# A change to a kernel

A Trainium2 kernel in Tile for eight cores. Each change is traced through the code before it is run; then its result is given, and at the end why.

## The inputs

From the reference program:

~~~python
kernel_name = 'mk_metaformer_d1_conv_nchw128_057886'
~~~

The reference program's inputs, by name, type and shape, before any split over the cores:

~~~text
x: bfloat16 [4, 128, 128, 128]
L0_conv_ln0_g: bfloat16 [128]
L0_conv_ln0_b: bfloat16 [128]
L0_conv_ln1_g: bfloat16 [128]
L0_conv_ln1_b: bfloat16 [128]
L0_conv_ln2_g: bfloat16 [128]
L0_conv_ln2_b: bfloat16 [128]
L0_conv_W_out: bfloat16 [128, 128]
L0_conv_W_whiten: bfloat16 [128, 128]
L0_conv_W_key: bfloat16 [512, 128]
L0_conv_W_recep: bfloat16 [128, 128]
L0_conv_W_value: bfloat16 [128, 512]
L0_ffn_W: bfloat16 [128, 128]
L0_ffn_V: bfloat16 [128, 128]
L0_ffn_gamma: bfloat16 [128]
L0_ffn_beta: bfloat16 [128]
~~~

## The kernel

This version passes the check below.

~~~python
import concourse.tile as tile
from concourse import mybir, bass
from concourse.libnrt import PhysicalAddress, get_dma_mask_from_physical
A = mybir.AluOpType
AF = mybir.ActivationFunctionType
ET = mybir.EngineType
BF = mybir.dt.bfloat16
F32 = mybir.dt.float32
I32 = mybir.dt.int32
C = 128
T = 16384
TOK = 8192
SIZES = [1024, 2048, 2048, 2048, 1024]
NS = len(SIZES)
AT = [sum(SIZES[:i]) for i in range(NS)]
TL = 1024
SUB = 16
W = 6
HW = 8
KAPPA = 1.25
WAVES = [(256, 2, 1), (1536, 4, 3)] + [(1024, 4, 2)] * 6 + [(256, 4, 1)]
PIECES = [(w, n // k) for w, (n, _, k) in enumerate(WAVES) for _ in range(k)]
SLOTS = 2
def input_shard_spec():
    return {}
class Buf:
    def __init__(self, pool=None, phys=None, ready=0.0):
        self.pool, self.phys, self.ready = pool, phys, ready
        self.writers, self.readers, self.left = [], [], 0
class Task:
    pass
EARLY = 4.57
PRI = {'41': 0.9, 'P0': 17.1, 'B4': -5.4, 'B2': -14.6, 'C4': -30.4, 'D2': -7.5, '40': 3.7, 'P3': -71.1, 'a1': -49.6, 'P4': 21.2, '12': -1.6, '42': 3.6, '11': -59.3, '14': 26.0, 'D3': -4.4, 'P2': 11.7, 'B0': -5.6, 'P1': -40.1, 'D4': 6.3, 'a2': 3.4, '43': 116.1, 'a4': 1.7, 'A1': 1.5, 'B1': 27.4, '13': -7.0, 'D1': 2.2, 'A0': -2.2, 'A3': 2.0, 'C2': 42.3, 'D0': 12.8, '44': 11.4}
FILL = 0.7
TICK, COLD = 3.413, 1.62
MAGIC = float(0x5F3759DF)
MAGIC1, KR = float(0x5F201000), -0.703125
BIAS = {"v": 1.16, "s": 0.98, "g": 0.4}
LAT = {"p": 0.22, "v": 0.17, "s": 0.2, "g": 0.2, "d": 0.95, "q": 0.3}
class Sched:
    def __init__(self):
        self.tasks, self.pools, self.tag, self.rank = [], {}, "P", 0
    def pool(self, name, tiles):
        self.pools[name] = [[t, 0.0] for t in tiles]
    def op(self, engs, fn, r=(), w=(), part=False, lag=0.0, thin=False):
        t = Task()
        t.lag, t.thin = lag, thin
        t.tag, t.rank, t.key = self.tag, self.rank, f"{self.tag[0]}{self.rank}"
        t.engs, t.fn, t.deps, t.bufs = engs, fn, set(), list(dict.fromkeys([*r, *w]))
        t.ready = max([b.ready for b in t.bufs], default=0.0)
        for b in r:
            t.deps.update(b.writers)
        for b in w:
            if not part:
                t.deps.update(b.writers)
                t.deps.update(b.readers)
                b.writers, b.readers = [], []
            b.writers.append(t)
        for b in r:
            b.readers.append(t)
        for b in t.bufs:
            b.left += 1
        t.deps.discard(t)
        self.tasks.append(t)
        return t
    def run(self):
        succ = {t: [] for t in self.tasks}
        for t in self.tasks:
            for d in t.deps:
                succ[d].append(t)
        for t in reversed(self.tasks):
            e, c = min(t.engs.items(), key=lambda x: x[1])
            t.bl = c + max([0.0] + [LAT[e] + s.bl for s in succ[t]])
            t.wait = len(t.deps)
        free = dict.fromkeys("pvsgqd", 0.0)
        free["p"] = 7.0
        cols = {0: 4000.0, 1: 4000.0}
        def cost(e, c, at):
            if e == "p" and cols.get(int(at / TICK) - 1, 0.0) < 3060:
                return c * COLD
            return c * BIAS.get(e, 1.0)
        def streamed(at, end, n):
            while at < end:
                k = int(at / TICK + 1e-6)
                to = min(end, (k + 1) * TICK)
                cols[k] = cols.get(k, 0.0) + n * (to - at)
                at = to
        live = [t for t in self.tasks if not t.wait]
        order = []
        while live:
            cand = []
            for t in live:
                at = t.ready
                new = [b for b in t.bufs if b.pool and b.phys is None]
                spots = [min((x[1] for x in self.pools[b.pool] if x[1] is not None), default=None) for b in new]
                if None in spots:
                    continue
                at = max([at, *spots])
                e, c = min(t.engs.items(), key=lambda x: max(at, free[x[0]]) + cost(x[0], x[1], max(at, free[x[0]])))
                cand.append((max(at, free[e]), e, c, t))
            assert cand, [(t.fn, [b.pool for b in t.bufs if b.pool and b.phys is None]) for t in live][:20]
            first = min(cand, key=lambda x: x[0])
            near = [x for x in cand if x[1] == first[1] and x[0] <= first[0] + 0.15]
            at, e, c, t = max(near, key=lambda x: x[3].bl - EARLY * x[3].rank + PRI.get(x[3].key, 0.0))
            if e == "p":
                gap, c = at - free["p"], cost(e, c, at)
                t.fill = max(0, int((gap - 0.15) * FILL / (0.066 if c < t.engs[e] * 1.1 else 0.107)))
                if t.fill:
                    streamed(free["p"], at, t.fill * 128 / gap)
                if not t.thin:
                    streamed(at, at + c, 1947 * t.engs[e] / c)
            t.at, t.eng, t.end = at, e, at + c
            free[e] = t.end
            for b in t.bufs:
                if b.pool and b.phys is None:
                    spot = min((x for x in self.pools[b.pool] if x[1] is not None), key=lambda x: x[1])
                    b.phys, b.spot, spot[1] = spot[0], spot, None
            for b in t.bufs:
                b.left -= 1
                b.ends = max(getattr(b, "ends", 0.0), t.end)
                if b.pool and not b.left:
                    b.spot[1] = b.ends + 0.2
            live.remove(t)
            order.append(t)
            for s in succ[t]:
                s.ready = max(s.ready, t.end + s.lag + (LAT[e] if s.engs.keys() != {e} or e in "vd" else 0.03))
                s.wait -= 1
                if not s.wait:
                    live.append(s)
        assert len(order) == len(self.tasks)
        self.busy = {e: sum(t.end - t.at for t in order if t.eng == e) for e in free}
        self.span = max(t.end for t in order)
        return sorted(order, key=lambda t: t.at)
def _peer(arm, r):
    base = arm.logical - arm.logical % 8
    for pnc in range(8):
        pa = PhysicalAddress.from_rid_pnc(arm.pa.rid, pnc, arm.node_id_4)
        if pa.to_logical() == base + r:
            return pa
    raise AssertionError("no such rank")
def kernel(tc, ins, outs):
    nc = tc.nc
    v, s, g, pe, sp = nc.vector, nc.scalar, nc.gpsimd, nc.tensor, nc.sync
    PS = bass.MemoryType.PSUM
    out = outs[0].rearrange("b c h w -> b c (h w)")
    x = ins["x"].rearrange("b c h w -> b c (h w)")
    s.preload_act_table_set("silu_and_others")
    pid_sp = sp.partition_id()
    pid_v = v.partition_id()
    with tc.sbuf_pool(name="const", bufs=1) as cp, tc.sbuf_pool(name="keep", bufs=1) as kp:
        NB = TOK // TL
        xall = kp.tile([128, TOK], BF, name="xall")
        xb = [xall[:, i * TL:(i + 1) * TL] for i in range(NB)]
        for i in range(NB):
            src = x[bass.ds(pid_sp // 2, 1), :, bass.ds((pid_sp % 2) * TOK + i * TL, TL)]
            sp.dma_start(out=xb[i], in_=src.squeeze(0))
        ub = kp.tile([128, HW + TOK], BF, name="ub")
        def colvec(name, q, keep=None):
            t16 = cp.tile([128, 1], BF, name=name + "_h")
            q.dma_start(out=t16[:], in_=ins[name].rearrange("(p a) -> p a", a=1))
            t = cp.tile([128, 1], F32, name=name + "_f")
            v.tensor_copy(t[:], t16[:])
            if keep is not None:
                keep[name[8:]] = t16
            return t
        g0, b0 = [colvec("L0_conv_" + k, s) for k in ("ln0_g", "ln0_b")]
        mhalf = cp.tile([128, 16], F32, name="mhalf")
        v.memset(mhalf[:], -0.5)
        warm = cp.tile([128, 128], BF, name="warm")
        v.memset(warm[:], 0.0)
        ident = cp.tile([128, 128], F32, name="ident")
        v.memset(ident[:], 1.0)
        g.affine_select(out=ident[:], in_=ident[:], pattern=[[-1, 128]], compare_op=A.is_equal, fill=0.0, base=0, channel_multiplier=1)
        identh = cp.tile([128, 128], BF, name="identh")
        v.tensor_copy(identh[:], ident[:])
        cm = cp.tile([128, 128], F32, name="cm")
        v.tensor_scalar(cm[:], ident[:], -1.0 / C, None, A.add)
        ones = cp.tile([128, 1], BF, name="ones")
        v.memset(ones[:], 1.0 / C)
        id38 = cp.tile([128, 128], F32, name="id38")
        v.tensor_scalar(id38[:], ident[:], KR, None, A.mult)
        id38h = cp.tile([128, 128], BF, name="id38h")
        v.tensor_copy(id38h[:], id38[:])
        mask8 = cp.tile([128, 8], F32, name="mask8")
        v.memset(mask8[:], 0.0)
        for r in (1, 3, 5, 7):
            v.memset(mask8[:, r:r + 1], 1.0)
        msk = cp.tile([128, 1], F32, name="msk")
        v.tensor_copy(msk[:], mask8[:, bass.ds(pid_v, 1)])
        m1 = cp.tile([128, 128], BF, name="m1")
        g0t = cp.tile([128, 128], BF, name="g0t")
        wot = cp.tile([128, 128], BF, name="wot")
        wk = cp.tile([128, 512], BF, name="wk")
        wr = cp.tile([128, 128], BF, name="wr")
        wv = cp.tile([128, 4, 128], BF, name="wv")
        wu = cp.tile([128, 128], BF, name="wu")
        wcn = cp.tile([128, 128], F32, name="wcn")
        vt = cp.tile([128, 128], BF, name="vt")
        c1 = cp.tile([128, 1], F32, name="c1")
        b02 = cp.tile([128, 1], F32, name="b02")
        bk = cp.tile([128, 4], F32, name="bk")
        br = cp.tile([128, 1], F32, name="br")
        gabs = cp.tile([128, 128], F32, name="gabs")
        gsum = cp.tile([128, 1], F32, name="gsum")
        flag = cp.tile([1, 2], F32, name="flag")
        vec = {}
        pay = kp.tile([128, 8], F32, name="pay")
        every = kp.tile([128, 8, 8], F32, name="every")
        ENG = {"p": pe, "v": v, "s": s, "g": g, "d": sp}
        with tc.sbuf_pool(name="big", bufs=1) as bp, tc.tile_pool(name="pb", bufs=1, space=PS) as pb:
            half_ = {}
            def ld(key, ap, shape):
                vec[key] = bp.tile(shape, BF, name="w_" + key)
                g.dma_start(out=vec[key][:], in_=ap)
            for k in ("ln1_g", "ln1_b"):
                vec[k] = colvec("L0_conv_" + k, g)
            ld("wo", ins["L0_conv_W_out"][:, :], [128, 128])
            ld("wk", ins["L0_conv_W_key"].rearrange("(a p) c -> p a c", p=128), [128, 4, 128])
            ld("ww", ins["L0_conv_W_whiten"][:, :], [128, 128])
            for k in ("ln2_g", "ln2_b"):
                vec[k] = colvec("L0_conv_" + k, g, half_)
            ld("wr", ins["L0_conv_W_recep"][:, :], [128, 128])
            ld("wv", ins["L0_conv_W_value"][:, :], [128, 512])
            ld("wf", ins["L0_ffn_W"][:, :], [128, 128])
            ld("v", ins["L0_ffn_V"][:, :], [128, 128])
            vec["gam"], vec["bet"] = colvec("L0_ffn_gamma", g), colvec("L0_ffn_beta", g)
            b2h = half_["ln2_b"]
            S = Sched()
            gam8 = cp.tile([128, 1], F32, name="gam8")
            v.tensor_scalar(gam8[:], vec["gam"][:], 8 ** 0.5, None, A.mult)
            half = kp.tile([128, max(n // ll for n, ll, _ in WAVES)], BF, name="half")
            v.memset(half[:], 0.5)
            def pool(name, n, shape, dt, p=bp):
                S.pool(name, [p.tile(shape, dt, name=f"{name}{i}") for i in range(n)])
            pool("ps", 3, [128, TL], F32, pb)
            banks = [pb.tile([128, 512], F32, name=f"bank{i}") for i in range(2)]
            spare = banks[1][:, 384:512]
            def keep_busy(n):
                for _ in range(n):
                    pe.matmul(spare, warm[:], warm[:], start=True, stop=True)
            S.pool("rows", [k[:, h * 192:h * 192 + 192] for k in banks for h in range(2)])
            pool("sq", 6, [128, TL], BF)
            pool("xa", 3, [128, TL], BF)
            pool("sl", 3, [128, TL], BF)
            pool("z", 3, [128, TL], BF)
            pool("th", 3, [128, TL], BF)
            pool("rkv", 2, [128, TL], BF)
            pool("kk", 3, [128, 4, TL], BF)
            pool("bc2", 3, [128, 2, SUB * 128], BF)
            pool("bc1", 3, [128, SUB * 128], BF)
            pool("yb", 6, [48, 128], BF)
            pool("y3", 6, [128, 48], F32)
            pool("yh", 6, [128, 32], BF)
            pool("sm", 24, [128, 16], F32)
            pool("wf32", 7, [128, 512], BF)
            def fixed(tile, ready=0.0):
                return Buf(phys=tile, ready=ready)
            X = [fixed(xb[b], 6.6 + 0.85 * b + 1.0) for b in range(NB)]
            U = [fixed(ub[:, HW + b * TL: HW + (b + 1) * TL]) for b in range(NB)]
            bnt = bp.tile([128, TOK // 512, 6], F32, name="bns")
            BN = [fixed(bnt[:, 2 * b:2 * b + 2, :]) for b in range(NB)]
            XS = [fixed(bp.tile([128, TL], BF, name=f"xs{b}")) for b in range(NB)]
            T0 = [fixed(bp.tile([128, TL], BF, name=f"t0{b}")) for b in range(NB)]
            R0 = 7.0
            G0, B0 = fixed(g0, R0), fixed(b0, R0)
            CM, ID, IDH, ID38, ONES = [fixed(a, R0) for a in (cm, ident, identh, id38, ones)]
            LD = {k: fixed(vec[k], at) for k, at in dict(ln1_g=12., ln1_b=12., wo=12., wk=13., ww=14., ln2_g=15., ln2_b=15.,
                                                         wr=15., wv=15., wf=16., v=16.).items()}
            m1f = cp.tile([128, 128], F32, name="m1f")
            rhs2 = cp.tile([128, 2], BF, name="rhs2")
            mc = cp.tile([128, 1], F32, name="mc")
            sel = cp.tile([48, 16, 128], BF, name="sel")
            v.memset(rhs2[:], 1.0 / C)
            on = bp.tile([128, 128], F32, name="on")
            v.memset(on[:], 1.0 / C)
            c2 = bp.tile([128, 1], F32, name="c2")
            cmh = bp.tile([128, 128], BF, name="cmh")
            v.tensor_copy(cmh[:], cm[:])
            a0 = bp.tile([128, 128], F32, name="a0")
            crow = bp.tile([48, 128], BF, name="crow")
            M1, M1F, C1, RHS2, MC, SEL, G0T, B02, WOT, WK, WR, WV, WU, WCN, VT, BK, BR, ON, C2, A0, CROW = [
                fixed(a) for a in (m1, m1f, c1, rhs2, mc, sel, g0t, b02, wot, wk, wr, wv, wu, wcn, vt, bk, br, on, c2, a0, crow)]
            def mm(out, pairs, n, cost=0.3):
                return out, pairs, n, cost
            def matmul1(lb, rb, n, lhsT=None, rhs=None, cost=0.3):
                o = Buf("ps")
                S.op({"p": cost}, lambda e: e.matmul(o.phys[:, 0:n], lhsT or lb.phys[:], rhs or rb.phys[:], start=True, stop=True), [lb, rb], [o])
                return o
            def ev(dst, src, n, cost=0.3, scale=1.0, view=None):
                S.op({"s": cost}, lambda e: e.activation(view if view is not None else dst.phys[:, 0:n], src.phys[:, 0:n], AF.Identity, scale=scale), [src], [dst])
            def prep1():
                S.op({"v": 0.2}, lambda e: e.tensor_scalar(a0[:], cm[:], g0[:], None, A.mult), [CM, G0], [A0])
                p = matmul1(CM, A0, 128)
                ev(M1, p, 128)
                S.op({"v": 0.2}, lambda e: e.tensor_copy(m1f[:], p.phys[:, 0:128]), [p], [M1F])
                q = matmul1(CM, B0, 1)
                S.op({"v": 0.1}, lambda e: e.tensor_copy(c1[:], q.phys[:, 0:1]), [q], [C1])
                w = matmul1(M1F, C1, 1)
                S.op({"v": 0.1}, lambda e: e.tensor_scalar(rhs2[:, 1:2], w.phys[:, 0:1], 1.0 / C, None, A.mult), [w], [RHS2])
                S.op({"v": 0.1}, lambda e: e.tensor_tensor(c2[:], c1[:], c1[:], A.mult), [C1], [C2])
                o = matmul1(ON, C2, 1)
                S.op({"v": 0.1}, lambda e: e.tensor_scalar(mc[:], o.phys[:, 0:1], 1e-5, None, A.add), [o], [MC])
                cr = matmul1(C1, ID, 128, lhsT=c1[:].to_broadcast([128, 128]))
                S.op({"s": 0.2}, lambda e: e.activation(crow[32:48, :], cr.phys[32:48, 0:128], AF.Identity), [cr], [CROW])
                S.op({"v": 2.2, "g": 4.2}, lambda e: e.tensor_tensor(sel[32:48], crow[32:48].unsqueeze(1).to_broadcast([16, 16, 128]),
                                                           identh[32:48, 32:48].unsqueeze(2).to_broadcast([16, 16, 128]), A.mult), [CROW, IDH], [SEL])
                d = matmul1(A0, ID, 128)
                ev(G0T, d, 128, scale=2.0)
                S.op({"v": 0.1}, lambda e: e.tensor_scalar(b02[:], b0[:], 2.0, None, A.mult), [B0], [B02])
                ev(WOT, matmul1(LD["wo"], IDH, 128, cost=0.15), 128, scale=2.0)
            def transpose4(src, get):
                o = Buf("ps")
                def fn(e):
                    for a in range(4):
                        e.matmul(o.phys[:, a * 128:(a + 1) * 128], get(a), identh[:], start=True, stop=True)
                S.op({"p": 0.5}, fn, [src, IDH], [o])
                return o
            def prep3():
                def big(n=512):
                    return Buf("wf32")
                wkt, ww, pk, wrt, pr = big(), LD["ww"], big(), big(), big()
                ev(wkt, transpose4(LD["wk"], lambda a: vec["wk"][:, a, :]), 512, 0.5)
                p = Buf("ps")
                S.op({"p": 0.3}, lambda e: e.matmul(p.phys[:, 0:512], ww.phys[:], wkt.phys[:], start=True, stop=True), [ww, wkt], [p])
                ev(pk, p, 512, 0.5)
                ev(wrt, matmul1(LD["wr"], IDH, 128, cost=0.15), 128)
                p2 = Buf("ps")
                S.op({"p": 0.15}, lambda e: e.matmul(p2.phys[:, 0:128], ww.phys[:], wrt.phys[:, 0:128], start=True, stop=True), [ww, wrt], [p2])
                ev(pr, p2, 128)
                p3 = Buf("ps")
                def bias(e):
                    for a in range(4):
                        e.matmul(p3.phys[:, a:a + 1], pk.phys[:, a * 128:(a + 1) * 128], b2h[:], start=True, stop=True)
                    e.matmul(p3.phys[:, 4:5], pr.phys[:, 0:128], b2h[:], start=True, stop=True)
                S.op({"p": 0.4}, bias, [pk, pr, LD["ln2_b"]], [p3])
                ev(BK, p3, 4)
                S.op({"s": 0.1}, lambda e: e.activation(br[:], p3.phys[:, 4:5], AF.Identity, scale=0.5), [p3], [BR])
                pk2, pr2 = big(), big()
                S.op({"s": 0.65}, lambda e: e.activation(pk2.phys[:], pk.phys[:], AF.Identity, scale=vec["ln2_g"][:]), [pk, LD["ln2_g"]], [pk2])
                S.op({"s": 0.3}, lambda e: e.activation(pr2.phys[:, 0:128], pr.phys[:, 0:128], AF.Identity, scale=vec["ln2_g"][:]), [pr, LD["ln2_g"]], [pr2])
                p4, p5 = Buf("ps"), Buf("ps")
                S.op({"p": 0.3}, lambda e: e.matmul(p4.phys[:, 0:512], cmh[:], pk2.phys[:], start=True, stop=True), [CM, pk2], [p4])
                ev(WK, p4, 512, 0.5)
                S.op({"p": 0.15}, lambda e: e.matmul(p5.phys[:, 0:128], cmh[:], pr2.phys[:, 0:128], start=True, stop=True), [CM, pr2], [p5])
                ev(WR, p5, 128)
                ev(WV, transpose4(LD["wv"], lambda a: vec["wv"][:, a * 128:(a + 1) * 128]), 512, 0.5, view=wv[:].rearrange("p a c -> p (a c)"))
            def prep4():
                wft = Buf("wf32")
                ev(wft, matmul1(LD["wf"], IDH, 128, cost=0.15), 128)
                for dst, swap in ((WU, 0), (WCN, 1)):
                    p = Buf("ps")
                    S.op({"p": 0.15}, lambda e, p=p, swap=swap: e.matmul(p.phys[:, 0:128], wft.phys[:, 0:128] if swap else cmh[:],
                                                                       cmh[:] if swap else wft.phys[:, 0:128], start=True, stop=True), [CM, wft], [p])
                    ev(dst, p, 128)
                ev(VT, matmul1(LD["v"], IDH, 128, cost=0.15), 128)
                gram = matmul1(LD["v"], LD["v"], 128, cost=0.15)
                GA, GS, FL = fixed(gabs), fixed(gsum), fixed(flag)
                S.op({"s": 0.3}, lambda e: e.activation(gabs[:], gram.phys[:, 0:128], AF.Abs, accum_out=gsum[:]), [gram], [GA, GS])
                gt = matmul1(GS, ID, 128, lhsT=gsum[:].to_broadcast([128, 128]))
                S.op({"v": 0.2}, lambda e: e.tensor_reduce(flag[:, 0:1], gt.phys[0:1, 0:128], axis=mybir.AxisListType.X, op=A.max), [gt], [FL])
                S.op({"v": 0.1}, lambda e: e.tensor_scalar(flag[:, 1:2].bitcast(I32), flag[:, 0:1], KAPPA, None, A.is_le), [FL], [FL])
            def stats(rp, col, srcb, j0, two=False):
                def fn(e):
                    for q in range(TL // 128):
                        c = col + j0 + q
                        src = srcb.phys[:, q * 128:(q + 1) * 128]
                        if two:
                            e.matmul(rp.phys[:, c:c + 17:16], src, rhs2[:], start=True, stop=True)
                        else:
                            e.matmul(rp.phys[:, c:c + 1], src, ones[:], start=True, stop=True)
                S.op({"p": 0.25}, fn, [srcb, RHS2 if two else ONES], [rp], part=True, thin=True)
            def small(cost, f, r):
                o = Buf("sm")
                S.op({"v": cost}, lambda e: f(o.phys), r, [o])
                return o
            def rsqrt(vv, n, y, at):
                Y = lambda: y.phys[:, at:at + n]
                h = small(0.08, lambda o: v.tensor_scalar(o[:, 0:n].bitcast(I32), vv.phys[:, 0:n].bitcast(I32), 1, None, A.logical_shift_right), [vv])
                g_ = small(0.08, lambda o: v.tensor_scalar(o[:, 0:n].bitcast(I32), h.phys[:, 0:n].bitcast(I32), -1.0, MAGIC1, A.mult, A.add), [h])
                a = small(0.08, lambda o: v.tensor_tensor(o[:, 0:n], g_.phys[:, 0:n], g_.phys[:, 0:n], A.mult), [g_])
                w = small(0.08, lambda o: v.tensor_tensor(o[:, 0:n], a.phys[:, 0:n], vv.phys[:, 0:n], A.mult), [a, vv])
                S.op({"v": 0.08}, lambda e: e.scalar_tensor_tensor(Y(), w.phys[:, 0:n], 2.391, g_.phys[:, 0:n], op0=A.subtract, op1=A.mult), [w, g_], [y], part=True)
            def variance(rp, E, n, k, eps):
                m2 = Buf("sm")
                S.op({"s": 0.17}, lambda e: e.activation(m2.phys[:, 0:n], rp.phys[:, 0:n], AF.Square, scale=k ** 0.5), [rp], [m2])
                d = small(0.09, lambda o: v.scalar_tensor_tensor(o[:, 0:n], rp.phys[:, E:E + n], k, m2.phys[:, 0:n], op0=A.mult, op1=A.subtract), [rp, m2])
                return small(0.08, lambda o: v.tensor_scalar(o[:, 0:n], d.phys[:, 0:n], 0.0, eps, A.max, A.add), [d])
            def transposed(rp, y, rows):
                S.op({"p": 0.3}, lambda e: e.matmul(rp.phys[0:rows, 64:192], y.phys[:, 0:rows], id38[:], start=True, stop=True), [y, ID38], [rp], part=True)
                yb = Buf("yb")
                S.op({"s": 0.18}, lambda e: e.activation(yb.phys[0:rows, :], rp.phys[0:rows, 64:192], AF.Identity), [rp], [yb])
                return yb
            nst = [0]
            def to_all(yb, n, k):
                nst[0] += 1
                dr = nc.dram_tensor(f"rows{nst[0]}", [16 * k, 128], BF)
                D, bc = Buf(), Buf(f"bc{k}")
                S.op({"s": 0.45}, lambda e: e.dma_start(out=dr[:, :], in_=yb.phys[0:16 * k, :]), [yb], [D])
                src = dr[:, :].rearrange("(k q) t -> k (q t)", k=k)[:, 0:n * 128].unsqueeze(0).broadcast_to([128, k, n * 128])
                S.op({"d": 1.56 * k * n / 16}, lambda e: e.dma_start(out=bc.phys[:, :, 0:n * 128] if k > 1 else bc.phys[:, 0:n * 128].unsqueeze(1), in_=src),
                     [D], [bc], lag=2.7)
                return bc
            def spread(yh, j0, dst):
                o = Buf("ps")
                def fn(e):
                    for q in range(TL // 128):
                        e.matmul(o.phys[:, q * 128:(q + 1) * 128], yh.phys[:, j0 + q:j0 + q + 1].to_broadcast([128, 128]), id38h[:], start=True, stop=True)
                S.op({"p": 0.6}, fn, [yh], [o, dst] if dst.pool else [o], part=True)
                return o
            def scaled(dst, src, how, t, k=0):
                kind, b, n = how
                if kind == "fast":
                    o = spread(b, 16 * k + t * TL // 128, dst)
                    S.op({"v": 1.15}, lambda e: e.tensor_tensor(dst.phys[:], src.phys[:], o.phys[:], A.mult), [src, o], [dst])
                else:
                    def fn(e):
                        bc = b.phys[:, k, t * TL:(t + 1) * TL] if kind == 2 else b.phys[:, t * TL:(t + 1) * TL]
                        e.tensor_tensor(dst.phys[:], src.phys[:], bc, A.mult)
                    S.op({"v": 0.61, "g": 2.08}, fn, [src, b], [dst])
            def chain_a(rp, i, fast):
                n = SIZES[i] // 128
                S.tag = f"a{i}"
                vv = variance(rp, 32, n, 1.0 + 1e-5, 1e-11)
                y3 = Buf("y3")
                if n < 16:
                    S.op({"v": 0.08}, lambda e: e.memset(y3.phys[:], 0.0), [vv], [y3])
                rsqrt(vv, n, y3, 0)
                Y = lambda a: y3.phys[:, 16 * a:16 * a + n]
                q = small(0.08, lambda o: v.scalar_tensor_tensor(o[:, 0:n], Y(0), KR, rp.phys[:, 48:48 + n], op0=A.mult, op1=A.mult), [y3, rp])
                r = small(0.08, lambda o: v.scalar_tensor_tensor(o[:, 0:n], rp.phys[:, 16:16 + n], 2.0, q.phys[:, 0:n], op0=A.mult, op1=A.add), [rp, q])
                w = small(0.08, lambda o: v.scalar_tensor_tensor(o[:, 0:n], r.phys[:, 0:n], KR, Y(0), op0=A.mult, op1=A.mult), [r, y3])
                x_ = small(0.08, lambda o: v.tensor_scalar(o[:, 0:n], w.phys[:, 0:n], mc[:], 1e-5, A.add, A.max), [w, MC])
                rsqrt(x_, n, y3, 32)
                S.op({"v": 0.08}, lambda e: e.scalar_tensor_tensor(Y(1), Y(2), KR, Y(0), op0=A.mult, op1=A.mult), [y3], [y3], part=True)
                yb = transposed(rp, y3, 48)
                if fast:
                    yh = Buf("yh")
                    S.op({"v": 0.08}, lambda e: e.tensor_copy(yh.phys[:], y3.phys[:, 0:32]), [y3], [yh])
                    return ("fast", yh, n), yb
                return (2, to_all(yb, n, 2), n), yb
            def chain(rp, i, eps, fast):
                n = SIZES[i] // 128
                S.tag = f"{eps}{i}"
                vv = variance(rp, 16, n, 1.0, eps)
                if fast:
                    yh = Buf("yh")
                    rsqrt(vv, n, yh, 0)
                    return "fast", yh, n
                y3 = Buf("y3")
                if n < 16:
                    S.op({"v": 0.08}, lambda e: e.memset(y3.phys[:], 0.0), [vv], [y3])
                rsqrt(vv, n, y3, 0)
                return 1, to_all(transposed(rp, y3, 16), n, 1), n
            def square(engs, src):
                o = Buf("sq")
                def fn(e):
                    if e is s:
                        e.activation(o.phys[:], src.phys[:], AF.Square)
                    else:
                        e.tensor_tensor(o.phys[:], src.phys[:], src.phys[:], A.mult)
                S.op(engs, fn, [src], [o])
                return o
            def mmN(e, ps, lhsT, rhs, start, stop):
                for h in range(TL // 512):
                    e.matmul(ps[:, h * 512:(h + 1) * 512], lhsT, rhs[:, h * 512:(h + 1) * 512], start=start, stop=stop)
            def tiles(i):
                return [(t, AT[i] // TL + t) for t in range(SIZES[i] // TL)]
            ANY = {"v": 0.61, "g": 2.08, "s": 0.96}
            def stage_a(i, fast):
                S.rank = i
                rp = Buf("rows")
                for t, b in tiles(i):
                    S.tag = f"A{b}"
                    j = t * TL // 128
                    ps = Buf("ps")
                    S.op({"p": 0.56}, lambda e, ps=ps, b=b: mmN(e, ps.phys, m1[:], xb[b], True, True), [M1, X[b]], [ps])
                    sq = Buf("sq")
                    S.op({"s": 0.92}, lambda e, ps=ps, sq=sq: e.activation(sq.phys[:], ps.phys[:], AF.Square), [ps], [sq])
                    stats(rp, 48, sq, j)
                    stats(rp, 0, X[b], j, two=True)
                    stats(rp, 32, square(ANY, X[b]), j)
                return chain_a(rp, i, fast)
            def stage_b(i, how, yb, fast):
                S.rank = i
                rp = Buf("rows")
                for t, b in tiles(i):
                    S.tag = f"B{b}"
                    xa, sl = Buf("xa"), Buf("sl")
                    scaled(xa, X[b], how, t, 1)
                    scaled(XS[b], X[b], how, t, 0)
                    ps, p2 = Buf("ps"), Buf("ps")
                    def first(e, ps=ps, xa=xa, t=t):
                        mmN(e, ps.phys, m1[:], xa.phys, True, False)
                        for q in range(TL // 128):
                            e.matmul(ps.phys[:, q * 128:(q + 1) * 128], sel[32:48, t * TL // 128 + q, :], yb.phys[32:48, :], start=False, stop=q % 4 == 3)
                    def second(e, p2=p2, sl=sl, b=b):
                        mmN(e, p2.phys, g0t[:], xs_(b), True, False)
                        mmN(e, p2.phys, wot[:], sl.phys, False, True)
                    S.op({"p": 1.1}, first, [M1, xa, SEL, yb], [ps, sl], part=True)
                    S.op({"s": 1.1}, lambda e, ps=ps, sl=sl: e.activation(sl.phys[:], ps.phys[:], AF.Silu, bias=vec["ln1_b"][:], scale=vec["ln1_g"][:]),
                         [ps, LD["ln1_b"], LD["ln1_g"]], [sl])
                    S.op({"p": 1.1}, second, [G0T, XS[b], WOT, sl], [p2])
                    def evac(e, p2=p2, b=b):
                        if e is s:
                            e.activation(T0[b].phys[:], p2.phys[:], AF.Identity, bias=b02[:])
                        else:
                            e.tensor_scalar(T0[b].phys[:], p2.phys[:], b02[:], None, A.add)
                    S.op({"s": 1.0, "v": 1.2}, evac, [p2, B02], [T0[b]])
                    stats(rp, 0, T0[b], t * TL // 128)
                    stats(rp, 16, square(ANY, T0[b]), t * TL // 128)
                return chain(rp, i, 4e-5, fast)
            def xs_(b):
                return XS[b].phys
            def stage_c(i, how, fast):
                S.rank = i
                rp = Buf("rows")
                for t, b in tiles(i):
                    S.tag = f"C{b}"
                    z, kk, th, rkv = Buf("z"), Buf("kk"), Buf("th"), Buf("rkv")
                    scaled(z, T0[b], how, t)
                    S.op({"v": 0.61, "g": 2.08}, lambda e, b=b: e.tensor_tensor(xb[b][:], xb[b][:], T0[b].phys[:], A.add), [X[b], T0[b]], [X[b]])
                    KA = [Buf() for _ in range(4)]
                    for a in range(4):
                        ps = Buf("ps")
                        S.op({"p": 0.56}, lambda e, ps=ps, a=a, z=z: mmN(e, ps.phys, wk[:, a * 128:(a + 1) * 128], z.phys, True, True), [WK, z], [ps, kk, th], part=True)
                        def relu(e, ps=ps, a=a, kk=kk):
                            if e is s:
                                e.activation(kk.phys[:, a, :], ps.phys[:], AF.Relu, bias=bk[:, a:a + 1])
                            else:
                                e.tensor_scalar(kk.phys[:, a, :], ps.phys[:], bk[:, a:a + 1], 0.0, A.add, A.max)
                        S.op({"s": 1.0, "v": 1.2}, relu, [ps, BK], [KA[a], kk], part=True)
                        S.op(ANY, lambda e, a=a, kk=kk: e.activation(kk.phys[:, a, :], kk.phys[:, a, :], AF.Square) if e is s else
                             e.tensor_tensor(kk.phys[:, a, :], kk.phys[:, a, :], kk.phys[:, a, :], A.mult),
                             [KA[a]], [KA[a], kk], part=True)
                        S.tasks[-1].deps.add(S.tasks[-2])
                    ps = Buf("ps")
                    S.op({"p": 0.56}, lambda e, ps=ps, z=z: mmN(e, ps.phys, wr[:], z.phys, True, True), [WR, z], [ps, kk, th], part=True)
                    S.op({"s": 1.0}, lambda e, ps=ps, th=th: e.activation(th.phys[:], ps.phys[:], AF.Tanh, bias=br[:], scale=0.5), [ps, BR], [th])
                    p2 = Buf("ps")
                    def value(e, p2=p2, kk=kk):
                        for a in range(4):
                            mmN(e, p2.phys, wv[:, a, :], kk.phys[:, a, :], a == 0, a == 3)
                    S.op({"p": 2.2}, value, [WV, kk], [p2])
                    S.op({"v": 1.16}, lambda e, p2=p2, th=th, rkv=rkv: e.scalar_tensor_tensor(rkv.phys[:], th.phys[:], 1.0, p2.phys[:], op0=A.add, op1=A.mult),
                         [p2, th], [rkv])
                    S.op({"v": 0.61}, lambda e, rkv=rkv, b=b: e.tensor_tensor(xb[b][:], xb[b][:], rkv.phys[:], A.add), [X[b], rkv], [X[b]])
                    stats(rp, 0, X[b], t * TL // 128)
                    stats(rp, 16, square(ANY, X[b]), t * TL // 128)
                return chain(rp, i, 1e-5, fast)
            def stage_d(i, how):
                S.rank = i
                for t, b in tiles(i):
                    S.tag = f"D{b}"
                    scaled(U[b], X[b], how, t)
                    ps = Buf("ps")
                    S.op({"p": 0.56}, lambda e, ps=ps, b=b: mmN(e, ps.phys, wu[:], U[b].phys, True, True), [WU, U[b]], [ps])
                    def bn(e, ps=ps, b=b):
                        for h in range(TL // 512):
                            e.bn_stats(BN[b].phys[:, h, :], ps.phys[:, h * 512:(h + 1) * 512])
                    S.op({"v": 1.2}, bn, [ps], [BN[b]])
            prep1()
            hA = [stage_a(i, i == 0) for i in range(NS)]
            S.tag, S.rank = "P", 0
            prep3()
            prep4()
            hB = [stage_b(i, *hA[i], i == 0) for i in range(NS)]
            hC = [stage_c(i, hB[i], i == NS - 1) for i in range(NS)]
            for i in range(NS):
                stage_d(i, hC[i])
            order = S.run()
            with tc.manual_schedule():
                keep_busy(58)
                for task in order:
                    if task.eng == "p":
                        keep_busy(task.fill)
                    task.fn(ENG[task.eng])
            v.bn_aggr(pay[:, 0:2], bnt[:])
            v.scalar_tensor_tensor(pay[:, 1:2], pay[:, 0:1], pay[:, 0:1], pay[:, 1:2], op0=A.mult, op1=A.add)
            v.memset(pay[:, 2:4], 0.0)
            v.tensor_copy(pay[:, 4:8], ub[:, TOK:TOK + HW].bitcast(F32))
        groups = [list(range(8))]
        with tc.collective(replica_groups=groups, shared_outs=[every[:]], sems=1) as cc:
            (recv,) = cc.sems
            inc = cc.remote_dma_broadcast_einops(every[:], pay[:], remote_sem=recv, repeat="R p f -> S p R f")
            cc.wait_inc(recv, inc, acquire=[every[:]])
        with tc.sbuf_pool(name="rec", bufs=1) as rp_, tc.sbuf_pool(name="rst", bufs=1) as rs, \
                tc.tile_pool(name="rps", bufs=1, space=PS) as rps, tc.sbuf_pool(name="land", bufs=1) as lp:
            land = [lp.tile([128, 7, n], BF, name=f"land{i}") for i, (_, n) in enumerate(PIECES)]
            s.preload_act_table_set("sigmoid_and_others")
            ss = rp_.tile([128, 2], F32, name="ss")
            v.reduce_sum(ss[:], every[:, :, 0:2].rearrange("p r f -> p f r"), axis=mybir.AxisListType.X)
            c_ = [rp_.tile([128, 1], F32, name=f"c{i}")[:] for i in range(8)]
            v.scalar_tensor_tensor(c_[0], ss[:, 0:1], 0.125, ss[:, 0:1], op0=A.mult, op1=A.mult)
            v.tensor_tensor(c_[1], ss[:, 1:2], c_[0], A.subtract)
            v.tensor_scalar(c_[1], c_[1], 0.0, 8e-5, A.max, A.add)
            g.tensor_tensor(c_[4], c_[1], mhalf[:, 0:1], A.pow)
            tt_ = rp_.tile([128, 16], F32, name="tt16")
            g.tensor_tensor(tt_[:], every[:, 0:2, :].rearrange("p a b -> p (a b)"), mhalf[:], A.pow)
            al = rp_.tile([128, 1], F32, name="al")
            v.tensor_tensor(al[:], gam8[:], c_[4], A.mult)
            wsc = rp_.tile([128, 128], BF, name="wsc")
            v.tensor_scalar(wsc[:], wcn[:], al[:], None, A.mult)
            nb = rp_.tile([128, 1], F32, name="nb")
            v.scalar_tensor_tensor(nb[:], ss[:, 0:1], -0.125, al[:], op0=A.mult, op1=A.mult)
            v.tensor_tensor(nb[:], nb[:], vec["bet"][:], A.add)
            wps = rps.tile([128, 128], F32, name="wps", bufs=1)
            pe.matmul(wps[:], wsc[:], identh[:], start=True, stop=True)
            wur = rp_.tile([128, 128], BF, name="wur")
            v.tensor_copy(wur[:], wps[:])
            v.tensor_copy(ub[:, 0:HW].bitcast(F32), every[:, bass.ds((pid_v // 2) * 2, 1), 4:8].squeeze(1))
            yv = rp_.tile([128, TOK], BF, name="yv")
            rec_ps = [[rps.tile([128, 512], F32, name=f"rp{k}{h}") for h in range(2)] for k in range(SLOTS)]
            rec_yw = [[rs.tile([128, 512], BF, name=f"yw{k}{h}") for h in range(2)] for k in range(SLOTS)]
            class Wave:
                def __init__(self, start, n, L, slot):
                    self.start, self.n, self.L, self.ch, self.slot = start, n, L, n // L, slot
                    self.step, self.prev = -W, half[:, 0:n // L]
                    self.feed(-W)
                def feed(self, step):
                    base = HW + self.start + step
                    ps = rec_ps[self.slot][step % 2][:, 0:self.ch]
                    pe.matmul(ps, wur[:], ub[:, base: base + (self.ch - 1) * self.L + 1: self.L], start=True, stop=False)
                def go(self):
                    k = self.step
                    ps = rec_ps[self.slot][k % 2][:, 0:self.ch]
                    pe.matmul(ps, vt[:], self.prev, start=False, stop=True)
                    if k + 1 < self.L:
                        self.feed(k + 1)
                    if k < 0:
                        dst = rec_yw[self.slot][k % 2][:, 0:self.ch]
                    else:
                        dst = yv[:, self.start + k: self.start + k + (self.ch - 1) * self.L + 1: self.L]
                    s.activation(dst, ps, AF.Sigmoid, bias=nb[:])
                    if k == -1 and self.start == 0:
                        v.tensor_scalar(dst[:, 0:1], dst[:, 0:1], msk[:], None, A.mult)
                    self.prev, self.step = dst, k + 1
                    return self.step == self.L
            def output(w):
                mine = [p for p in pieces if p[1] == w]
                for _, _, start, n in mine:
                    seg = yv[:, start:start + n]
                    v.tensor_tensor(seg, seg, xall[:, start:start + n], A.add)
                landed = [p for p in pieces if p[1] in {0: (), 1: (0, 1)}.get(w, (w,))]
                for arm in tc.SwitchCoreId([ET.Pool, ET.SP], n=128):
                    r = arm.logical % 8
                    if r:
                        dstp = _peer(arm, 0)
                        m = get_dma_mask_from_physical(arm.pa.phys, dstp.phys)
                        for i, _, start, n in mine:
                            cc.remote_dma(land[i][:, r - 1, :], yv[:, start:start + n], remote_sem=cc.sems[i], pid=dstp.pnc,
                                          routing_id=dstp.rid, dma_engine_mask=m)
                    else:
                        tot = sum(bin(get_dma_mask_from_physical(_peer(arm, q).phys, arm.pa.phys)).count("1") for q in range(1, 8))
                        if w == 0:
                            cc.wait_entry_barrier(synchronizes=[t[:] for t in land])
                        start, n = mine[0][2], WAVES[w][0]
                        sp.dma_start(out=out[0, :, start:start + n], in_=yv[:, start:start + n])
                        for i, _, start, n in landed:
                            cc.wait_inc(cc.sems[i], tot, acquire=[land[i][:]])
                            for h in (1, 0):
                                o = h * TOK + start
                                dst = out[1 - h:4, :, o:o + n].rearrange("b c t -> c b t")
                                sp.dma_start(out=dst, in_=land[i][:, 1 - h:7:2, :])
            pieces, at = [], 0
            for i, (w, n) in enumerate(PIECES):
                pieces.append((i, w, at, n))
                at += n
            contracts = nc.values_load(flag[0:1, 1:2].bitcast(I32), min_val=0, max_val=1)
            with tc.collective(replica_groups=groups, shared_outs=[t[:] for t in land], sems=len(PIECES)) as cc:
                todo = [(w, sum(n for n, *_ in WAVES[:w]), *WAVES[w][:2]) for w in range(len(WAVES))]
                active, slots = [], list(range(SLOTS))
                with tc.manual_schedule(engines={ET.PE, ET.Activation}):
                    while todo or active:
                        while todo and slots:
                            w, start, n, ll = todo.pop(0)
                            active.append((w, Wave(start, n, ll, slots.pop(0))))
                        for w, a in list(active):
                            if a.go():
                                active.remove((w, a))
                                slots.append(a.slot)
                                output(w)
            with tc.If(contracts == 0, preferred_fallthrough_block=False):
                GO = 32
                st = rp_.tile([128, 1 + GO], BF, name="st")
                uc = rp_.tile([128, GO], BF, name="uc")
                ends = rp_.tile([128, HW], BF, name="ends")
                all_ends = rp_.tile([128, 8, HW], BF, name="all_ends")
                all_out = nc.dram_tensor("all_out", [128, 8, TOK], BF)
                v.memset(st[:, 0:1], 0.0)
                def in_order():
                    with tc.For_i(0, TOK, GO) as at:
                        v.tensor_copy(uc[:], ub[:, HW:][:, bass.ds(at, GO)])
                        for k in range(GO):
                            ps = rec_ps[0][k % 2][:, 0:1]
                            pe.matmul(ps, wur[:], uc[:, k:k + 1], start=True, stop=False)
                            pe.matmul(ps, vt[:], st[:, k:k + 1], start=False, stop=True)
                            s.activation(st[:, k + 1:k + 2], ps, AF.Sigmoid, bias=nb[:])
                        v.tensor_copy(yv[:, bass.ds(at, GO)], st[:, 1:1 + GO])
                        v.tensor_copy(st[:, 0:1], st[:, GO:GO + 1])
                in_order()
                v.tensor_copy(ends[:], yv[:, TOK - HW:TOK])
                with tc.collective(replica_groups=groups, shared_outs=[all_ends[:], all_out[:, :, :]], sems=2, stream="slow") as cc:
                    inc = cc.remote_dma_broadcast_einops(all_ends[:], ends[:], remote_sem=cc.sems[0], repeat="R p f -> S p R f")
                    cc.wait_inc(cc.sems[0], inc, acquire=[all_ends[:]], block_collective=True)
                    v.tensor_scalar(st[:, 0:1], all_ends[:, bass.ds((pid_v // 2) * 2, 1), HW - 1:HW].squeeze(1), msk[:], None, A.mult)
                    in_order()
                    v.tensor_tensor(yv[:, :], yv[:, :], xall[:], A.add)
                    inc = cc.remote_dma_broadcast_einops(all_out[:, :, :], yv[:, :], remote_sem=cc.sems[1], repeat="R p f -> S p R f")
                    cc.wait_inc(cc.sems[1], inc, acquire=[all_out[:, :, :]])
                    for h in range(2):
                        g.dma_start(out=out[:, :, h * TOK:(h + 1) * TOK].rearrange("b c t -> c b t"), in_=all_out[:, h:8:2, :])
~~~

## The check

Each version is built for the chip and then run in the instruction-level simulator with its race detector on. The run must end, and the outputs must be finite and agree with the reference within bounds. A version can fail by a data race, a semaphore race, a deadlock, NaN or inf, wrong values, a read of memory that it has not written, or a refusal by the build. The simulator fills memory that was never written with NaN and refuses most reads of bytes that still belong to an earlier tile. Tile gives a tile its slot at its first write; tiles of one tag take their slots in the order in which the code first writes them, while other ready work may be reordered; a deadlock over slots is found when the kernel is built.

## Change 1, to the kernel above

~~~diff
--- before.py
+++ after.py
@@ -18,9 +18,9 @@
 W = 6
 HW = 8
 KAPPA = 1.25
-WAVES = [(256, 2, 1), (1536, 4, 3)] + [(1024, 4, 2)] * 6 + [(256, 4, 1)]
+WAVES = [(256, 2, 1), (512, 4, 1), (768, 6, 2)] + [(1024, 4, 2)] * 6 + [(512, 4, 1)]
 PIECES = [(w, n // k) for w, (n, _, k) in enumerate(WAVES) for _ in range(k)]
-SLOTS = 2
+SLOTS = 3
 def input_shard_spec():
     return {}
 class Buf:
@@ -33,7 +33,6 @@
 PRI = {'41': 0.9, 'P0': 17.1, 'B4': -5.4, 'B2': -14.6, 'C4': -30.4, 'D2': -7.5, '40': 3.7, 'P3': -71.1, 'a1': -49.6, 'P4': 21.2, '12': -1.6, '42': 3.6, '11': -59.3, '14': 26.0, 'D3': -4.4, 'P2': 11.7, 'B0': -5.6, 'P1': -40.1, 'D4': 6.3, 'a2': 3.4, '43': 116.1, 'a4': 1.7, 'A1': 1.5, 'B1': 27.4, '13': -7.0, 'D1': 2.2, 'A0': -2.2, 'A3': 2.0, 'C2': 42.3, 'D0': 12.8, '44': 11.4}
 FILL = 0.7
 TICK, COLD = 3.413, 1.62
-MAGIC = float(0x5F3759DF)
 MAGIC1, KR = float(0x5F201000), -0.703125
 BIAS = {"v": 1.16, "s": 0.98, "g": 0.4}
 LAT = {"p": 0.22, "v": 0.17, "s": 0.2, "g": 0.2, "d": 0.95, "q": 0.3}
@@ -164,7 +163,7 @@
                 keep[name[8:]] = t16
             return t
         g0, b0 = [colvec("L0_conv_" + k, s) for k in ("ln0_g", "ln0_b")]
-        mhalf = cp.tile([128, 16], F32, name="mhalf")
+        mhalf = cp.tile([128, 1], F32, name="mhalf")
         v.memset(mhalf[:], -0.5)
         warm = cp.tile([128, 128], BF, name="warm")
         v.memset(warm[:], 0.0)
@@ -262,6 +261,7 @@
             XS = [fixed(bp.tile([128, TL], BF, name=f"xs{b}")) for b in range(NB)]
             T0 = [fixed(bp.tile([128, TL], BF, name=f"t0{b}")) for b in range(NB)]
             R0 = 7.0
+            GAM8 = fixed(gam8, 17.0)
             G0, B0 = fixed(g0, R0), fixed(b0, R0)
             CM, ID, IDH, ID38, ONES = [fixed(a, R0) for a in (cm, ident, identh, id38, ones)]
             LD = {k: fixed(vec[k], at) for k, at in dict(ln1_g=12., ln1_b=12., wo=12., wk=13., ww=14., ln2_g=15., ln2_b=15.,
@@ -351,7 +351,10 @@
                     p = Buf("ps")
                     S.op({"p": 0.15}, lambda e, p=p, swap=swap: e.matmul(p.phys[:, 0:128], wft.phys[:, 0:128] if swap else cmh[:],
                                                                        cmh[:] if swap else wft.phys[:, 0:128], start=True, stop=True), [CM, wft], [p])
-                    ev(dst, p, 128)
+                    if swap:
+                        S.op({"s": 0.3}, lambda e, p=p: e.activation(wcn[:], p.phys[:, 0:128], AF.Identity, scale=gam8[:]), [p, GAM8], [dst])
+                    else:
+                        ev(dst, p, 128)
                 ev(VT, matmul1(LD["v"], IDH, 128, cost=0.15), 128)
                 gram = matmul1(LD["v"], LD["v"], 128, cost=0.15)
                 GA, GS, FL = fixed(gabs), fixed(gsum), fixed(flag)
@@ -593,17 +596,16 @@
             v.scalar_tensor_tensor(c_[0], ss[:, 0:1], 0.125, ss[:, 0:1], op0=A.mult, op1=A.mult)
             v.tensor_tensor(c_[1], ss[:, 1:2], c_[0], A.subtract)
             v.tensor_scalar(c_[1], c_[1], 0.0, 8e-5, A.max, A.add)
-            g.tensor_tensor(c_[4], c_[1], mhalf[:, 0:1], A.pow)
-            tt_ = rp_.tile([128, 16], F32, name="tt16")
-            g.tensor_tensor(tt_[:], every[:, 0:2, :].rearrange("p a b -> p (a b)"), mhalf[:], A.pow)
-            al = rp_.tile([128, 1], F32, name="al")
-            v.tensor_tensor(al[:], gam8[:], c_[4], A.mult)
+            g.tensor_tensor(c_[2], c_[1], mhalf[:], A.pow)
+            v.scalar_tensor_tensor(c_[3], ss[:, 0:1], -0.125, gam8[:], op0=A.mult, op1=A.mult)
             wsc = rp_.tile([128, 128], BF, name="wsc")
-            v.tensor_scalar(wsc[:], wcn[:], al[:], None, A.mult)
+            v.tensor_scalar(wsc[:], wcn[:], c_[2], None, A.mult)
             nb = rp_.tile([128, 1], F32, name="nb")
-            v.scalar_tensor_tensor(nb[:], ss[:, 0:1], -0.125, al[:], op0=A.mult, op1=A.mult)
-            v.tensor_tensor(nb[:], nb[:], vec["bet"][:], A.add)
+            v.scalar_tensor_tensor(nb[:], c_[3], c_[2], vec["bet"][:], op0=A.mult, op1=A.add)
             wps = rps.tile([128, 128], F32, name="wps", bufs=1)
+            for src_, n in ((pay, 34), (ss, 24)):
+                for _ in range(n):
+                    pe.matmul(wps[:, 0:128], warm[:], src_[:, 0:1].bitcast(BF)[:, 0:1].to_broadcast([128, 128]), start=True, stop=True)
             pe.matmul(wps[:], wsc[:], identh[:], start=True, stop=True)
             wur = rp_.tile([128, 128], BF, name="wur")
             v.tensor_copy(wur[:], wps[:])
@@ -624,8 +626,6 @@
                     k = self.step
                     ps = rec_ps[self.slot][k % 2][:, 0:self.ch]
                     pe.matmul(ps, vt[:], self.prev, start=False, stop=True)
-                    if k + 1 < self.L:
-                        self.feed(k + 1)
                     if k < 0:
                         dst = rec_yw[self.slot][k % 2][:, 0:self.ch]
                     else:
@@ -635,6 +635,9 @@
                         v.tensor_scalar(dst[:, 0:1], dst[:, 0:1], msk[:], None, A.mult)
                     self.prev, self.step = dst, k + 1
                     return self.step == self.L
+                def ahead(self):
+                    if self.step < self.L:
+                        self.feed(self.step)
             def output(w):
                 mine = [p for p in pieces if p[1] == w]
                 for _, _, start, n in mine:
@@ -671,14 +674,16 @@
                 active, slots = [], list(range(SLOTS))
                 with tc.manual_schedule(engines={ET.PE, ET.Activation}):
                     while todo or active:
-                        while todo and slots:
+                        while todo and slots and sum(0.145 + 0.84e-3 * a.ch for _, a in active) < 0.63:
                             w, start, n, ll = todo.pop(0)
                             active.append((w, Wave(start, n, ll, slots.pop(0))))
-                        for w, a in list(active):
-                            if a.go():
-                                active.remove((w, a))
-                                slots.append(a.slot)
-                                output(w)
+                        done = [x for x in active if x[1].go()]
+                        for _, a in active:
+                            a.ahead()
+                        for w, a in done:
+                            active.remove((w, a))
+                            slots.append(a.slot)
+                            output(w)
             with tc.If(contracts == 0, preferred_fallthrough_block=False):
                 GO = 32
                 st = rp_.tile([128, 1 + GO], BF, name="st")
~~~

### Trace

1. The hunks in order.
   - WAVES becomes 256/2, 512/4, 768/6, six of 1024/4, then 512/4. SLOTS goes from 2 to 3.
   - `MAGIC` is deleted.
   - `mhalf` shrinks to [128, 1].
   - `GAM8` wraps `gam8` for the scheduler.
   - The `wcn` evacuation gains `scale=gam8[:]`.
   - After the gather, the `tt_` block and `al` go. `c_[2]` and `c_[3]` carry the scale and the shift, and 34 + 24 extra matmuls write `wps`.
   - `feed` moves out of `go` into `ahead`.
   - Wave admission gets a cost limit, and finished waves are collected in `done`.

2. Wave sums. 256+512+768+6*1024+512 = 8192 = TOK. The pieces are 1+1+2+12+1 = 17, the same count as before (1+3+12+1), so `sems=len(PIECES)` does not grow. The `land` tiles hold 7*8192*2 = 114688 bytes in both versions. Each n is divisible by its L: ch is 128, 128, 128, 256 (six times), 128. `half` needs max ch = 256 columns, and `half[:, 0:n // L]` stays inside. The `landed` map still defers piece 0 to wave 1; w = 1 selects pieces 0 and 1, each waited once.

3. Index bounds. Wave 2 starts at 768 with L = 6. `feed(5)` reads base 8+768+5 = 781 up to 781+127*6 = 1543, within 8200. `feed(-6)` of wave 0 starts at column 2, inside the halo. The last wave starts at 7680; step 3 reaches 8+7680+3+127*4 = 8199, the last column. Wave 2 writes `yv` with step 6 from offsets 0 to 5, covering all 768 columns before `output` reads them.

4. PSUM. `rec_ps` now has 3*2 = 6 tiles of one 2 KiB bank each, and `wps` takes one padded bank: 7 of 8. `pb` has closed by then. `rec_yw` grows by 2*1024 bytes per partition. The large tenants there are land 114688, yv 16384, xall 16384 and ub 16400, with small constants beside them, far below 208 KiB.

5. Recurrence order. One round on PE is `vt` for each active wave, then the feeds for step k+1. `feed(k+1)` opens bank (k+1)%2 of its slot with start=True; that bank was last read by the activation of step k-1. The `vt` of step k consumed that activation's output, so the bank is already free. The Trainium skill's PSUM page warns that a second opening matmul in one bank and quadrant clears the first group's bits. Does any other group open between a feed and its closing `vt`? Other slots use other banks, and a finished wave has step == L, so `ahead` feeds nothing. A new wave opens with `feed(-6)` in bank 0. The old wave ended at odd step L-1 in bank 1, and its last bank 0 group, L-2, is closed and read. Tile orders the write after that read. No cycle: every PE wait is on work from an earlier round or from before the loop.

6. Admission by hand. Costs are 0.2525 for ch 128 and 0.360 for ch 256. Round 1: 0, 0.2525 and 0.505 are below 0.63, so w0, w1 and w2 take slots 0, 1, 2. w0 takes 6+2 = 8 rounds; at round 9 the sum is 0.505 and w3 enters. w1 ends at round 10; 0.2525+0.360 = 0.613 admits w4. w2 ends at 12; 0.72 admits none. w3 ends at 18, w5 enters at 19; w4 ends at 20, w6 enters at 21. The end is w8 at 40 and w9 over 39 to 48. An empty `active` sums to 0, so the loop never stalls. Waves finish in index order, so each core sends and waits in the same order.

7. First mask. At k == -1 of wave 0, `v.tensor_scalar(dst[:, 0:1], ...)` writes `rec_yw[0][1]` after the activation and before the next `vt` reads it; only the other bank's feed lies between. Closed by tile dependencies.

8. Scheduler effect of `GAM8`. Could ready 17.0 reshuffle the tuned order or exhaust a pool? The op follows `wf` at 16, a transpose, an evacuation and a matmul: 16+0.15+0.22+0.29+0.2+0.15+0.22 = 17.2 at the earliest. The 17.0 never binds, and cost and dependencies match the old `ev`. The order is unchanged. `gam8` is written by VectorE before the scheduled block, and lives in `cp`.

9. Algebra. Old: `wsc = wcn*gam8*c4`, `nb = -0.125*ss0*gam8*c4 + bet`. New: `wcn` already carries `gam8` per partition, `wsc = wcn*c2`, and `nb = c3*c2 + bet` with `c3 = -0.125*ss0*gam8`. These are equal. Apart from `wcn` and `wsc`, all are fp32 [128, 1] SBUF operands starting at partition 0. `mhalf[:]` matches `c_[1]` in shape. `wcn` has no other reader. `MAGIC` has no reader; `rsqrt` uses `MAGIC1`. Nothing read `tt_`.

10. Extra matmuls. `pay` column 0 is written by `bn_aggr`, `ss` by `reduce_sum`, `warm` by a memset, so all bytes are written first. `pay` is also a source of the broadcast, but two reads need no order. The view is bf16 [128, 1] broadcast to 128 columns against a bf16 stationary operand; the output is 512 bytes of one bank. The loop rebinds `n`, but the earlier lambdas have already run and `Wave` has its own.

11. Can these matmuls make NaN? `bitcast(BF)[:, 0:1]` is the low half of an fp32 mean. An all-ones exponent field occurs in about 1 of 256 patterns, so over 128 channels and 8 cores one is nearly certain, and 0 times it is NaN in `wps`. Who reads it? The next `pe.matmul(wps[:], wsc[:], identh[:], start=True, stop=True)` covers all 128 columns and overwrites, and `wur` is copied only after it. Would a non-finite intermediate alone fail? In the passing kernel `tt_` raises `every` to -0.5, and `every` includes columns 2:4 set to 0.0, so inf in an unread result was tolerated there. That is evidence for GpSimd; whether a NaN read by a matmul is refused is not shown.

12. Weighing. Banks, indices, slots, piece semaphores and algebra close. The riskiest new access is the low-half bf16 read of `pay` and `ss`; the start=True matmul over the whole of `wps` discards what it produces. The forecast is a pass, with the remaining risk on NaN met on the way.

Verdict before the run: it passes the check (chance of passing: 73 in 100).

### Result

The version produced NaN or inf.

~~~text
concourse.bass_interp.WorkerFailure: Worker process crashed during simulation: 3 (exit code 1), 4 (exit code 1), 5 (exit code 1), 8 (exit code 1)
Worker 3 raised bass_rust.NonfiniteError: pay_164 has 128 nan elements, 0.78125%
(The other workers' errors are in this exception's `raised`, and on stderr.)
~~~

## Trying a fix

Step 11 named it: the low-half pattern in `pay` reads as bf16 NaN. The 128 elements, 0.78125% of 16384, match one partition broadcast to 128 columns. The repair must keep the `pay` and `ss` reads, yet read finite bytes: index 1, the high half, for both.

~~~diff
--- before.py
+++ after.py
@@ -606,5 +606,5 @@
             for src_, n in ((pay, 34), (ss, 24)):
                 for _ in range(n):
-                    pe.matmul(wps[:, 0:128], warm[:], src_[:, 0:1].bitcast(BF)[:, 0:1].to_broadcast([128, 128]), start=True, stop=True)
+                    pe.matmul(wps[:, 0:128], warm[:], src_[:, 0:1].bitcast(BF)[:, 1:2].to_broadcast([128, 128]), start=True, stop=True)
             pe.matmul(wps[:], wsc[:], identh[:], start=True, stop=True)
             wur = rp_.tile([128, 128], BF, name="wur")
~~~

The high half keeps the sign and exponent of a finite fp32 value, so its bf16 view is finite in both sources, and zero weights give zero. The slice stays within the two bf16 elements, and counts, banks and dependencies do not move. The remaining risk is a fault in the new wave order or in the numerics of the recurrence, which the early stop hid; the trace's steps 3 to 7 make that unlikely. Chance of passing: 90 in 100.

The patched version passed the check.

The run confirms that finite operands let the version pass; it was not run on a chip. The message names `pay`; the run does not show whether `ss` would have failed too, since one line serves both. The patch removes the NaN that the check refused, and the check was not loosened. It mends no wrong output: the products are discarded in both versions, so only the check is satisfied by it. It gives up nothing of the change; all 34 + 24 matmuls still read `pay` and `ss`. The printed code shows no other place to mend.

## Why change 1 failed

The rule, from the message and the code, is that a NaN in an operand that a plain matmul like these reads fails the check even when the product is discarded. Before the change no matmul read `pay` or `ss`: the filler in `keep_busy` read only `warm`, which is zero.

Only the checker objects, and by the code a chip would give the same outputs: the results go only to `wps`, and `pe.matmul(wps[:], wsc[:], identh[:], start=True, stop=True)` overwrites all 128 columns before `wur` copies them, as the Trainium skill's PSUM page states with its `first_mm` rule.

The trace in hindsight. Step 11 found the cause and left its effect open. The recount supports its "nearly certain": over 1024 values the chance of none is about 2%, and the chance of at least one on a single core is about 39%; four workers failed, and only worker 3's error is printed.

Step 11 was right that `tt_` is evidence for GpSimd only: it is a result nobody reads, and it says nothing of a matmul whose input operand is already NaN. The false step is step 12, which forecast a pass because the later matmul over `wps` discards the product, although the open question was the operand. The check as printed says that a version fails by NaN or inf and does not limit that failure to the outputs, so an overwrite of `wps` could not close the question.

Step 10 asked whether the bytes were written, not whether they make sense under the new dtype. The same hazard stood for `ss`, which the patched version mends in the same line. Step 7 says that only the other bank's feed lies between the mask and the next `vt`. That holds for wave 0's own slot only: the `go` calls of waves 1 and 2 and their feeds lie between as well. They use other slots, so its conclusion stands. The wave schedule, bounds and bank counts recount correctly.

To carry over. When a matmul reads fp32 data through a bf16 `bitcast`, treat the low half as arbitrary bits and estimate its chance of NaN; a discarded result does not spare the operand from a finiteness check. The high half of a finite fp32 value is finite.
